# A change to a kernel

A Trainium2 kernel in raw Bass for eight cores. Each change is traced through the code before it is run; then its result is given, and at the end why.

## The inputs

From the reference program:

~~~python
kernel_name = 'mk_prb_d1_jaxref_1024_5ec320'
~~~

The reference program's inputs, by name, type and shape, before any split over the cores:

~~~text
L0_attn_x: float32 [4, 4096, 1024]
L0_attn_Wq: float32 [1024, 1024]
L0_attn_Wk: float32 [1024, 1024]
L0_attn_Wv: float32 [1024, 2048]
L0_attn_Wg: float32 [1024, 2048]
L0_attn_Wgk1: float32 [1024, 16]
L0_attn_Wgk2: float32 [16, 1024]
L0_attn_bgk2: float32 [1024]
L0_attn_Wo: float32 [2048, 1024]
L0_attn_rms_w: float32 [512]
L0_ffn_gate_W: float32 [1024, 4]
L0_ffn_gate_b: float32 [4]
L0_ffn_W1: float32 [4, 1024, 1024]
L0_ffn_b1: float32 [4, 1024]
L0_ffn_g1: float32 [4, 1024]
L0_ffn_be1: float32 [4, 1024]
L0_ffn_W2: float32 [4, 1024, 1024]
L0_ffn_b2: float32 [4, 1024]
L0_ffn_g2: float32 [4, 1024]
L0_ffn_be2: float32 [4, 1024]
~~~

## The kernel

This version passes the check below. Parts that the changes do not touch are left out, as marked.

~~~python
import numpy as np
import concourse.bass as bass
import concourse.mybir as mybir
from concourse.bass_utils import run_bass_kernel_spmd
F32 = mybir.dt.float32
BF16 = mybir.dt.bfloat16
ALU = mybir.AluOpType
ACT = mybir.ActivationFunctionType
AXL = mybir.AxisListType
D = 1024
DK = 1024
DV = 2048
H = 4
HDK = DK // H
HDV = DV // H
NE = 4
LR = 16
NDC = D // 128
NKC = DK // 128
NVC = DV // 128
CH = 128
GN = 16.0
LN16 = float(np.log(1.0 / GN))
EPS = 1e-5
class Cfg:
    def __init__(self, ST=1024, NST=2, NPST=2, debug=False, stop_after=None):
        self.ST = ST
        self.NST = NST
        self.NPST = NPST
        self.T = ST * NST
        self.P = ST * NPST
        self.NTC = ST // 128
        self.NBLK = ST // 512
        self.debug = debug
        self.stop_after = stop_after
class Sem:
    def __init__(self, h, name):
        self.h = h
        self.n = 0
        self.name = name
class Prog:
    ENGINES = ("sync", "scalar", "vector", "tensor", "gpsimd")
    def __init__(self):
        self.q = {e: [] for e in self.ENGINES}
    def emit(self, eng, fn, wait=(), inc=None, inck=1):
        wait = tuple((s, v) for (s, v) in wait if v > 0)
        for s, v in wait:
            assert v <= s.n, f"wait on future {s.name}: {v} > {s.n}"
        if inc is not None:
            inc.n += inck
        def run(e, fn=fn, wait=wait, inc=inc, inck=inck):
            for s, v in wait:
                e.wait_ge(s.h, v)
            r = fn(e)
            if inc is not None:
                r.then_inc(inc.h, inck)
        self.q[eng].append(run)
def _rearr(ap):
    return ap.rearrange("(c p) n -> p c n", p=128)
MM_TAGS = []
MM_BIR = {}
def build(cfg: Cfg):
# ... lines 63 to 66 left out
    ST, NTC, NBLK = cfg.ST, cfg.NTC, cfg.NBLK
    NCH = ST // CH
    dt = nc.dram_tensor
    x_tm = dt("x_tm", [cfg.T, D], F32, kind="ExternalInput").ap()
    xp_tm = dt("xp_tm", [cfg.P, D], F32, kind="ExternalInput").ap()
# ... lines 72 to 78 left out
    Wk_p = dt("Wk_p", [D, DK], F32, kind="ExternalInput").ap()
    Wv_p = dt("Wv_p", [D, DV], F32, kind="ExternalInput").ap()
    Wgk1_p = dt("Wgk1_p", [128, NDC * LR], F32, kind="ExternalInput").ap()
    Wgk2_p = dt("Wgk2_p", [LR, DK], F32, kind="ExternalInput").ap()
    bgk2c_p = dt("bgk2c_p", [128, NKC], F32, kind="ExternalInput").ap()
# ... lines 84 to 104 left out
        def dout(nm, shape, dtp):
            dbg[nm] = dt("dbg_" + nm, shape, dtp, kind="ExternalOutput").ap()
# ... lines 107 to 118 left out
    TOP = 224 * 1024 - 64
    arena = nc.alloc_sbuf_tensor("arena", [128, 207 * 1024], mybir.dt.uint8)
    BASE = nc.lookup_mloc(arena).addr
    cur = [BASE]
    offs = {}
    def alloc(name, shape, dtype, at=None):
        nbytes = int(np.prod(shape[1:])) * (2 if dtype == BF16 else 4)
        if at is None:
            a = (cur[0] + 31) // 32 * 32
            cur[0] = a + nbytes
        else:
            a = at
        assert a + nbytes <= TOP, f"SBUF overflow at {name}: {a + nbytes}"
        offs[name] = a
        return nc.alloc_sbuf_tensor_at(name, list(shape), dtype, offset=a)
    s_xn = alloc("s_xn", [128, NDC, ST], BF16)
    s_qg = alloc("s_qg", [128, NKC, ST], BF16)
    s_kd = alloc("s_kd", [128, NKC, ST], BF16)
    s_kgT = alloc("s_kgT", [128, NCH, NKC, 128], BF16)
    s_S = alloc("s_S", [128, NKC, HDV], BF16)
# ... lines 139 to 141 left out
    big0 = (cur[0] + 31) // 32 * 32
# ... lines 143 to 161 left out
    v0 = (cur[0] + 31) // 32 * 32
# ... lines 163 to 169 left out
    si0 = (cur[0] + 31) // 32 * 32
# ... lines 171 to 184 left out
    s_cols = alloc("s_cols", [128, 2, 8, NTC], F32)
    s_mcol = alloc("s_mcol", [128, 2, 4, NTC], F32)
    s_gsc = alloc("s_gsc", [128, 96], F32)
# ... lines 188 to 191 left out
    s_wgk1 = alloc("s_wgk1", [128, NDC, LR], BF16)
    s_gateW = alloc("s_gateW", [128, NDC, NE], BF16)
    s_rms = alloc("s_rms", [128, 4], F32)
    s_bgk = alloc("s_bgk", [128, NKC], F32)
# ... lines 196 to 201 left out
    s_cv = alloc("s_cv", [128, 3], F32)
    assert cur[0] <= BASE + 207 * 1024, f"SBUF arena overflow: {cur[0] - BASE}"
    print("SBUF used:", cur[0] - BASE)
    pa = nc.alloc_psum_tensor("pa", [128, 512], F32)
    pb = nc.alloc_psum_tensor("pb", [128, 512], F32)
    pc_ = nc.alloc_psum_tensor("pc", [128, 512], F32)
    pd = nc.alloc_psum_tensor("pd", [128, 512], F32)
    pf1 = nc.alloc_psum_tensor("pf1", [128, 1024], F32)
    pf2 = nc.alloc_psum_tensor("pf2", [128, 1024], F32)
    sem_ctx = []
    P = Prog()
    def mksem(name):
        cm = nc.semaphore(name)
        h = cm.__enter__()
        sem_ctx.append(cm)
        return Sem(h, name)
    gd = mksem("gd")
# ... lines 219 to 229 left out
    te = mksem("te")
    ve = mksem("ve")
    sc = mksem("sc")
    def slotv(i, c, n):
        return wslot[i][:, :].rearrange("p (c n) -> p c n", n=n)[:, 0:c, :]
    def g_op(fn, wait=()):
        P.emit("gpsimd", fn, wait=wait, inc=pl)
    def g_dma(dst_ap, src_ap, wait=(), sem=None):
        P.emit("gpsimd", lambda e, d=dst_ap, s=src_ap: e.dma_start(out=d, in_=s),
               wait=wait, inc=sem or gd, inck=16)
    def x_dma(dst_ap, src_ap, wait=()):
        P.emit("scalar", lambda e, d=dst_ap, s=src_ap: e.dma_start(out=d, in_=s),
               wait=wait, inc=xd, inck=16)
    def t_dma(dst_ap, src_ap, wait=()):
        P.emit("sync",
               lambda e, d=dst_ap, s=src_ap: e.dma_start(out=d, in_=s, transpose=True),
               wait=wait, inc=tp, inck=16)
    def mm(out, lhsT, rhs, start, stop, wait=(), inc=None):
        import sys as _sys
        tag = _sys._getframe(1).f_lineno
        wdesc = ",".join(f"{s.name}>={v}" for s, v in wait)
        def _do(e, o=out, l=lhsT, r=rhs, st=start, sp=stop, tag=tag, wd=wdesc):
            ret = e.matmul(out=o, lhsT=l, rhs=r, start=st, stop=sp)
            try:
                MM_BIR[ret.ins.name] = (tag, wd)
            except Exception:
                pass
            return ret
        P.emit("tensor", _do, wait=wait, inc=inc)
    def v_op(fn, wait=(), inc=None):
        P.emit("vector", fn, wait=tuple(wait) + ((ve, ve.n),), inc=inc or ve)
    def s_op(fn, wait=(), inc=None):
        P.emit("scalar", fn, wait=tuple(wait) + ((sc, sc.n),), inc=inc or sc)
    wu_i = [0]
    wu_freed = [None, None, None, None]
    def wu_next(dram_ap2d):
        i = wu_i[0] % 4
        wu_i[0] += 1
        r, ncol = dram_ap2d.shape
        w = [wu_freed[i]] if wu_freed[i] is not None else []
        g_dma(slotv(i, r // 128, ncol), _rearr(dram_ap2d), wait=w, sem=gsl[i])
        return i
    def wu_done(i):
        wu_freed[i] = (te, te.n)
    class Rot:
        def __init__(self, banks):
            self.banks = banks
            self.mark = [None] * len(banks)
            self.i = 0
        def next(self):
            b = self.i % len(self.banks)
            self.i += 1
            m = self.mark[b]
            return self.banks[b], ([m] if m is not None else [])
        def done(self, sem):
            b = (self.i - 1) % len(self.banks)
            self.mark[b] = (sem, sem.n)
    rot = Rot([pa, pb])
    rot2 = Rot([pc_, pd, pf2[:, 512:1024]])
# ... lines 289 to 296 left out
    cm = gd.n
    v_op(lambda e: e.memset(s_S[:, :, :], 0.0), wait=[(gd, cm)])
    ones1 = c_or1[0:1, 0:128]
    def stage_A_blk(x_src, t0, blk, cpar, load_w, sq_w=()):
        par = blk % 2
        bsl = s_xt[:, par, :, :]
        xnb = s_xntm[:, par, :, :]
        rows = x_src[t0 + blk * 512: t0 + (blk + 1) * 512, :]
        g_dma(bsl[:, :, :], _rearr(rows), wait=[(gx, gx.n)] + list(load_w), sem=gx)
        gw = gx.n
        q = s_cols[:, cpar]
        for i in range(4):
            tc = blk * 4 + i
            s_op(lambda e, b=bsl, xn=xnb, i=i, tc=tc: e.activation(
                out=xn[:, i, :], in_=b[:, i, :], func=ACT.Square,
                accum_out=s_ssq[:, 2, tc:tc + 1]),
                wait=[(gx, gw), (gd, cm)] +
                     (([(tg[par], tg[par].n)] + list(sq_w)) if i == 0 else []))
            v_op(lambda e, b=bsl, q=q, i=i, tc=tc: e.reduce_sum(
                out=q[:, 0, tc:tc + 1], in_=b[:, i, :], axis=AXL.X),
                wait=[(gx, gw)])
        t = slice(blk * 4, blk * 4 + 4)
        v_op(lambda e, q=q, t=t: e.tensor_scalar(
            out=q[:, 1, t], in0=q[:, 0, t], scalar1=1.0 / D, scalar2=None,
            op0=ALU.mult), wait=[(ve, ve.n)])
        v_op(lambda e, q=q, t=t: e.tensor_tensor(
            out=q[:, 2, t], in0=q[:, 1, t], in1=q[:, 1, t], op=ALU.mult))
        v_op(lambda e, q=q, t=t: e.scalar_tensor_tensor(
            out=q[:, 3, t], in0=s_ssq[:, 2, t], scalar=1.0 / D, in1=q[:, 2, t],
            op0=ALU.mult, op1=ALU.subtract), wait=[(sc, sc.n)])
        s_op(lambda e, q=q, t=t: e.activation(out=q[:, 4, t], in_=q[:, 3, t],
             func=ACT.Ln, bias=s_cv[:, 0:1]), wait=[(ve, ve.n)])
        s_op(lambda e, q=q, t=t: e.activation(out=q[:, 5, t], in_=q[:, 4, t],
             func=ACT.Exp, scale=-0.5))
        v_op(lambda e, q=q, t=t: e.scalar_tensor_tensor(
            out=q[:, 6, t], in0=q[:, 1, t], scalar=-1.0, in1=q[:, 5, t],
            op0=ALU.mult, op1=ALU.mult), wait=[(sc, sc.n)])
        v_op(lambda e, q=q, t=t: e.tensor_scalar(
            out=q[:, 7, t], in0=q[:, 5, t], scalar1=1.0, scalar2=None,
            op0=ALU.add))
        for i in range(4):
            tc = blk * 4 + i
            v_op(lambda e, q=q, i=i, tc=tc, b=bsl, xn=xnb: e.tensor_scalar(
                out=xn[:, i, :], in0=b[:, i, :],
                scalar1=q[:, 5, tc:tc + 1], scalar2=q[:, 6, tc:tc + 1],
                op0=ALU.mult, op1=ALU.add),
                wait=[(ve, ve.n)])
        return (par, xnb, blk, (ve, ve.n))
    def stage_A_xpose(blks, xn_free):
        xnm = []
        first = [xn_free] if xn_free is not None else []
        for par, xnb, blk, am in blks:
            for i in range(4):
                tc = blk * 4 + i
                P.emit("sync",
                       lambda e, tc=tc, i=i, xn=xnb:
                       e.dma_start(out=s_xn[:, :, tc * 128:(tc + 1) * 128],
                                   in_=xn[:, i, :].rearrange("p (c n) -> p c n", n=128),
                                   transpose=True),
                       wait=[am] + first, inc=tg[par], inck=16)
                first = []
            xnm.append((tg[par], tg[par].n))
        return xnm
    def stage_A(x_src, t0, cpar):
        blks = [stage_A_blk(x_src, t0, blk, cpar, ()) for blk in range(NBLK)]
        return stage_A_xpose(blks, None)
    b_done = [None]
    g_marks = [[]]
    wu_pref = [None]
    gtm = [None]
    wfm_pending = [None]
    def load_B_smalls(smalls, gate):
        wgk1d, wgk2d, bgk2d = smalls
        pre = [(gd, gd.n), (te, te.n), (sc, sc.n)]
        g_dma(s_wgk1[:, :, :],
              wgk1d.rearrange("p (c n) -> p c n", n=LR), wait=pre)
        g_dma(s_wgk2[:, :, :], wgk2d.rearrange("k (c n) -> k c n", n=128))
        g_dma(s_bgk[:, :], bgk2d)
        if gate:
            g_dma(s_gateW[:, :, :],
                  gateW.rearrange("p (c n) -> p c n", n=NE))
        return gd.n
    def stage_B(gw, gate, xnm, epar=0, stop=None, mid=None):
        if stop == "Bs":
            return None, None
        if gate:
            for tc in range(NTC):
                for dc in range(NDC):
                    mm(pf2[:, tc * 4:(tc + 1) * 4],
                       s_xn[:, dc, tc * 128:(tc + 1) * 128], s_gateW[:, dc, :],
                       start=(dc == 0), stop=False,
                       wait=[(gd, gw), xnm[tc // 4]] if dc == 0 else [])
                mm(pf2[:, tc * 4:(tc + 1) * 4], ones1, s_gateb[:, :],
                   start=False, stop=True, inc=te if tc == NTC - 1 else None)
            gtm[0] = (te, te.n)
        for blk in range(NBLK):
            ps, w0 = rot.next()
            for dc in range(NDC):
                mm(ps[0:16, :], s_wgk1[:, dc, :],
                   s_xn[:, dc, blk * 512:(blk + 1) * 512],
                   start=(dc == 0), stop=(dc == NDC - 1),
                   wait=(w0 + [(gd, gw), xnm[blk]]) if dc == 0 else [],
                   inc=te if dc == NDC - 1 else None)
            v_op(lambda e, ps=ps, blk=blk: e.tensor_copy(
                out=s_gk1[:, blk * 512:(blk + 1) * 512], in_=ps[0:16, :]),
                wait=[(te, te.n)])
            rot.done(ve)
        if stop == "B0":
            return None, None
        for kc in range(NKC):
            for blk in range(NBLK):
                ps, w0 = rot.next()
                bsl = slice(blk * 512, (blk + 1) * 512)
                mm(ps[:, :], s_wgk2[:, kc, :], s_gk1[:, bsl], start=True,
                   stop=True,
                   wait=w0 + ([(ve, ve.n)] if kc == 0 and blk == 0 else []),
                   inc=te)
                s_op(lambda e, ps=ps, kc=kc, bsl=bsl: e.activation(
                    out=s_sg[:, kc, bsl], in_=ps[:, :], func=ACT.Sigmoid,
                    bias=s_bgk[:, kc:kc + 1]),
                    wait=[(te, te.n)] + ([(gd, gw)] if kc == 0 and blk == 0 else []))
                rot.done(sc)
        if gate:
# ... lines 420 to 423 left out
            def gsl_(i):
                return g[:, i:st4:4]
# ... lines 426 to 451 left out
            s_op(lambda e: e.activation(out=g[:, 0:st4], in_=g[:, 0:st4],
                 func=ACT.Exp), wait=[(ve, ve.n)])
            s_op(lambda e: e.activation(out=g[:, st4 + 40:st4 + 40 + NTC],
                 in_=g[:, st4 + 40:st4 + 40 + NTC], func=ACT.Exp))
# ... lines 456 to 470 left out
            for tc in range(NTC):
                v_op(lambda e, tc=tc: e.tensor_scalar(
                    out=s_wc[:, tc, :], in0=g[:, tc * 4:(tc + 1) * 4],
                    scalar1=g[:, st4 + 48 + tc:st4 + 49 + tc], scalar2=None,
                    op0=ALU.mult), wait=[(ve, ve.n)])
            wfm_pending[0] = (ve, ve.n)
        if mid is not None:
# ... lines 478 to 480 left out
        for hf in range(2):
            s_op(lambda e, hf=hf: e.activation(
                out=s_bb[:, hf * 4:(hf + 1) * 4, :], in_=s_sg[:, hf * 4:(hf + 1) * 4, :],
                func=ACT.Ln),
                wait=[(xd, xd.n), (ve, ve.n)] if hf == 0 else [])
            lnm = sc.n
            for kc in range(hf * 4, (hf + 1) * 4):
                for c in range(NCH):
                    v_op(lambda e, kc=kc, c=c: e.tensor_tensor_scan(
                        out=s_bb[:, kc, c * 128:(c + 1) * 128],
                        data0=c_os[:, :], data1=s_bb[:, kc, c * 128:(c + 1) * 128],
                        initial=0.0, op0=ALU.mult, op1=ALU.add),
                        wait=[(sc, lnm)] if (kc == hf * 4 and c == 0) else [])
            bbok_h = ve.n
            s_op(lambda e, hf=hf: e.activation(
                out=s_Em[:, hf * 4:(hf + 1) * 4, :], in_=s_bb[:, hf * 4:(hf + 1) * 4, :],
                func=ACT.Exp, scale=-1.0 / GN),
                wait=[(ve, bbok_h)] + ([(te, te.n), (tp, tp.n)] if hf == 0 else []))
            emms.append((sc, sc.n))
            s_op(lambda e, hf=hf: e.activation(
# ... lines 501 to 503 left out
        for hf in range(2):
# ... lines 505 to 509 left out
        return eqms, emms
    def proj_fm(dst, Wd, gate_sb, eq_marks, jb_ok=None):
        first = True
        firstjb = [jb_ok] if jb_ok else []
# ... lines 514 to 521 left out
        for blk in range(NBLK):
            bsl = slice(blk * 512, (blk + 1) * 512)
            for kc in range(NKC):
# ... lines 525 to 527 left out
                for dc in range(NDC):
                    mm(ps[:, :],
                       slotv(slot, NDC, 512)[:, dc, k2 * 128:(k2 + 1) * 128],
                       s_xn[:, dc, bsl], start=(dc == 0), stop=(dc == NDC - 1),
                       wait=(w0 + [(gsl[slot], gws[half])] +
                             ([(ve, ve.n)] if first else [])) if dc == 0 else [],
                       inc=te if dc == NDC - 1 else None)
# ... lines 535 to 547 left out
                v_op(lambda e, jb=jb, kc=kc, bsl=bsl: e.tensor_tensor(
                    out=dst[:, kc, bsl], in0=jb, in1=gate_sb[:, kc, bsl],
                    op=ALU.mult), wait=[(sc, sc.n)])
                jbtt[hj] = (ve, ve.n)
            bmarks.append((ve, ve.n))
        wu_done(slots[0])
        wu_done(slots[1])
        return bmarks
    def proj_tm(dst, Wd, act, vm, pre_slot=None, ev_w=(), ded=None):
        first = True
        evw = list(ev_w)
        for q4 in range(4):
# ... lines 560 to 567 left out
            for tc in range(NTC):
                ps, w0 = rot.next()
                for dc in range(NDC):
                    mm(ps[:, :], s_xn[:, dc, tc * 128:(tc + 1) * 128],
                       wview[:, dc, :],
                       start=(dc == 0), stop=(dc == NDC - 1),
                       wait=(w0 + [gwait] +
                             ([vm] if first else [])) if dc == 0 else [],
                       inc=te if dc == NDC - 1 else None)
# ... lines 577 to 582 left out
                else:
                    s_op(lambda e, ps=ps, tc=tc, q4=q4: e.activation(
                        out=dst[:, tc, q4 * 512:(q4 + 1) * 512], in_=ps[:, :],
                        func=act), wait=[(te, te.n)] + evw)
                    evw = []
                    rot.done(sc)
            if slot is not None:
                wu_done(slot)
    def stage_C(prefix, eq_marks, em_marks, pre=(None, None),
                ded=(None, None), epar=0):
        vm = (te, te.n)
        proj_tm(s_v, Wv_p if prefix else Wv, None, vm, pre_slot=pre[0],
                ded=ded[0])
        if not prefix:
            proj_tm(s_silu, Wg, ACT.Silu, vm, pre_slot=pre[1],
                    ev_w=g_marks[0], ded=ded[1])
        qbm = None
        if not prefix:
            qbm = proj_fm(s_qg, Wq, s_Eq, eq_marks, jb_ok=eq_marks[1])
        kbm = proj_fm(s_kd, Wk_p if prefix else Wk, s_Em, em_marks,
                      jb_ok=None if not prefix else eq_marks[1])
        tpms = []
        for kc in range(NKC):
            prev_tp = tp.n
            for c in range(NCH):
                v_op(lambda e, kc=kc, c=c: e.tensor_scalar(
                    out=s_kgs[:, c * 128:(c + 1) * 128],
                    in0=s_kd[:, kc, c * 128:(c + 1) * 128],
                    scalar1=s_eb[:, epar, kc, c:c + 1], scalar2=None,
                    op0=ALU.mult),
                    wait=[(ve, ve.n), (tp, prev_tp)] +
                         ([eq_marks[1], (tg[0], tg[0].n), (tg[1], tg[1].n)]
                          if (kc == 0 and c == 0) else []))
            t_dma(s_kgT[:, :, kc, :],
                  s_kgs[:, 0:NCH * 128].rearrange("p (c n) -> p c n", n=128),
                  wait=[(ve, ve.n), (te, te.n), (sc, sc.n)])
            tpms.append((tp, tp.n))
        return tpms, qbm, kbm
    def stage_DE(prefix, tpms, qbm=None, kbm=None, epar=0):
        tp0 = tp.n
        xd0 = xd.n
# ... lines 624 to 647 left out
        def diag_build(c):
            for r in range(NKC):
                w0 = [] if dg_te[r] is None else [dg_te[r]]
                if c == 0 and r == 0:
                    w0 = w0 + [(sc, ebm)]
                v_op(lambda e, r=r, c=c: e.tensor_scalar(
                    out=s_diag[:, r, :], in0=c_idb[:, :],
                    scalar1=s_eb[:, epar, r, c:c + 1],
                    scalar2=None, op0=ALU.mult), wait=w0)
            return ve.n
        dgv = diag_build(0)
        for c in range(NCH):
            if not prefix:
                for h in range(H):
                    for k in range(2):
# ... lines 663 to 670 left out
                        mm(pf2[:, h * 128:(h + 1) * 128],
                           s_kd[:, kc, c * 128:(c + 1) * 128],
                           s_qg[:, kc, c * 128:(c + 1) * 128],
                           start=(k == 0), stop=(k == 1), wait=w0,
                           inc=te if k == 1 else None)
                atm = te.n
# ... lines 677 to 684 left out
                for h in range(H):
# ... lines 686 to 689 left out
                    mm(po[:, :], s_AT[:, h, :], s_v[:, c, h * 512:(h + 1) * 512],
                       start=True, stop=False, wait=w0)
                    for k in range(2):
                        kc = 2 * h + k
# ... lines 694 to 697 left out
                    v_op(lambda e, po=po, h=h: e.tensor_copy(
                        out=s_ogc[:, h * 512:(h + 1) * 512], in_=po[:, :]),
                        wait=[(te, teo)] + ([tpms[-1]] if (c == 0 and h == 0)
                                            else []))
                    rot.done(ve)
# ... lines 703 to 708 left out
            def state_rows(c=c):
                nonlocal scpy, dgv
                for r in range(NKC):
                    pS, w2 = rot2.next()
                    mm(pS[:, :], s_diag[:, r, :], s_S[:, r, :], start=True,
                       stop=False, wait=w2 + ([(ve, dgv)] if r == 0 else []))
                    mm(pS[:, :], s_kgT[:, c, r, :],
                       s_v[:, c, (r // 2) * 512:(r // 2 + 1) * 512],
                       start=False, stop=True,
                       wait=[tpms[r]] if c == 0 else [], inc=te)
                    dg_te[r] = (te, te.n)
                    s_op(lambda e, pS=pS, r=r: e.activation(
# ... lines 721 to 728 left out
            if not prefix:
# ... lines 730 to 737 left out
                for h in range(H):
                    v_op(lambda e, h=h: e.tensor_scalar(
                        out=s_ogc[:, h * 512:(h + 1) * 512],
                        in0=s_ogc[:, h * 512:(h + 1) * 512],
                        scalar1=s_gsc[:, 84 + h:85 + h], scalar2=None,
                        op0=ALU.mult), wait=[(sc, scm)] if h == 0 else [])
                    v_op(lambda e, h=h, c=c: e.tensor_tensor(
                        out=s_ogc[:, h * 512:(h + 1) * 512],
# ... lines 746 to 760 left out
                for q in range(4):
                    for vci in range(4):
                        vc = q * 4 + vci
                        for dmh in range(2):
# ... lines 765 to 773 left out
                            mm(pf1[:, dmh * 512:(dmh + 1) * 512], s_ogf[:, vc, :],
                               slotv(slots[q], 4, 1024)[:, vci,
                                                        dmh * 512:(dmh + 1) * 512],
                               start=(vc == 0), stop=(vc == 15), wait=w0,
                               inc=te if (vc == 15 and dmh == 1) else None)
                wom = (te, te.n)
                v_op(lambda e, c=c: e.tensor_copy(out=s_attn[:, c, :],
                     in_=pf1[:, :]), wait=[wom])
                f1m = (ve, ve.n)
                state_rows()
# ... lines 784 to 786 left out
    def ln_cols(par, wcol, prev_colread):
        q = s_mcol[:, par, :, :]
        v_op(lambda e, q=q, par=par: e.tensor_tensor(
            out=q[:, 0, :], in0=s_scol[:, par, :, 0], in1=s_scol[:, par, :, 1],
            op=ALU.add), wait=[(sc, sc.n)])
        scolread = (ve, ve.n)
        v_op(lambda e, q=q: e.tensor_scalar(out=q[:, 0, :], in0=q[:, 0, :],
# ... lines 794 to 800 left out
        s_op(lambda e, q=q: e.activation(out=q[:, 2, :], in_=q[:, 1, :],
             func=ACT.Ln, bias=s_cv[:, 0:1]), wait=[(ve, ve.n)])
        s_op(lambda e, q=q: e.activation(out=q[:, 2, :], in_=q[:, 2, :],
             func=ACT.Exp, scale=-0.5))
        if wcol is not None:
            for tc in range(NTC):
                v_op(lambda e, q=q, tc=tc: e.tensor_scalar(
                    out=q[:, 2, tc:tc + 1], in0=q[:, 2, tc:tc + 1],
                    scalar1=s_wc[:, tc, wcol:wcol + 1], scalar2=None,
                    op0=ALU.mult), wait=[(sc, sc.n)])
        v_op(lambda e, q=q: e.scalar_tensor_tensor(
            out=q[:, 3, :], in0=q[:, 0, :], scalar=-1.0, in1=q[:, 2, :],
            op0=ALU.mult, op1=ALU.mult), wait=[(sc, sc.n), (ve, ve.n)])
        return scolread, ssqread, (ve, ve.n)
    def z_phase(srcv, dstv, slot_a, slot_b, brow, par, evac_gate, first_w,
# ... lines 816 to 818 left out
        for tc in range(NTC):
            for half in range(2):
# ... lines 821 to 823 left out
                for dc in range(NDC):
# ... lines 825 to 829 left out
                    mm(ps[:, :], srcv[:, dc, tc * 128:(tc + 1) * 128],
                       slotv(slot, NDC, 512)[:, dc, :],
                       start=(dc == 0), stop=False, wait=w1_)
                mm(ps[:, :], ones1, brow[0:1, half * 512:(half + 1) * 512],
                   start=False, stop=True, inc=te)
# ... lines 835 to 847 left out
            s_op(lambda e, tc=tc: e.activation(out=s_jb[:, :], in_=dstv[:, tc, :],
                 func=ACT.Square, accum_out=s_ssq[:, par, tc:tc + 1]), wait=w3)
            evms.append((sc, sc.n))
        wu_done(slot_a)
        wu_done(slot_b)
        return evms, (te, te.n)
    def apply1(e, zv, hv, par, relu_gate, p2gate, p3gate):
        marks = []
        p2m = p3m = None
        for tc in range(NTC):
# ... lines 858 to 860 left out
            v_op(lambda e_, tc=tc, zv=zv: e_.tensor_scalar(
                out=zv[:, tc, :], in0=zv[:, tc, :],
                scalar1=s_mcol[:, par, 2, tc:tc + 1],
                scalar2=s_mcol[:, par, 3, tc:tc + 1],
                op0=ALU.mult, op1=ALU.add), wait=w1_)
            w2_ = [p2gate] if (tc == 0 and p2gate is not None) else []
            v_op(lambda e_, tc=tc, zv=zv: e_.tensor_tensor(
                out=zv[:, tc, :], in0=zv[:, tc, :], in1=s_bc1[:, :],
                op=ALU.mult), wait=w2_)
            if tc == NTC - 1:
                p2m = (ve, ve.n)
            w3_ = [p3gate] if (tc == 0 and p3gate is not None) else []
            v_op(lambda e_, tc=tc, zv=zv: e_.tensor_tensor(
                out=zv[:, tc, :], in0=zv[:, tc, :], in1=s_bc2[:, :],
                op=ALU.add), wait=w3_)
            if tc == NTC - 1:
                p3m = (ve, ve.n)
# ... lines 878 to 883 left out
    def apply2_mix(e, zv, par, p2gate):
        marks = []
        p2m = None
        for tc in range(NTC):
# ... lines 888 to 890 left out
            v_op(lambda e_, tc=tc, zv=zv: e_.tensor_scalar(
                out=zv[:, tc, :], in0=zv[:, tc, :],
                scalar1=s_mcol[:, par, 2, tc:tc + 1],
                scalar2=s_mcol[:, par, 3, tc:tc + 1],
                op0=ALU.mult, op1=ALU.add), wait=w1_)
            w2_ = [p2gate] if (tc == 0 and p2gate is not None) else []
            v_op(lambda e_, tc=tc, zv=zv: e_.tensor_tensor(
                out=zv[:, tc, :], in0=zv[:, tc, :], in1=s_bc1[:, :],
                op=ALU.mult), wait=w2_)
            if tc == NTC - 1:
                p2m = (ve, ve.n)
# ... lines 902 to 906 left out
    def stage_F(side=None):
        for tc in range(NTC):
            P.emit("tensor", lambda e, tc=tc: e.transpose(
                out=pf1[0:4, 0:128], in_=s_wc[:, tc, :], identity=c_idf[:, :]),
                wait=([wfm_pending[0]] if tc == 0 else []) + [(ve, ve.n)], inc=te)
            v_op(lambda e, tc=tc: e.tensor_copy(out=s_wfm[0:4, tc, :],
                 in_=pf1[0:4, 0:128]), wait=[(te, te.n)])
        g_dma(s_be2[:, :], be2r[:, :], wait=[(te, te.n), (gd, gd.n)])
        be2m = gd.n
        for tc in range(NTC):
            for half in range(2):
                ps, w0 = rot.next()
                mm(ps[:, :], s_wfm[0:4, tc, :],
                   s_be2[0:4, half * 512:(half + 1) * 512],
                   start=True, stop=True,
                   wait=w0 + ([(gd, be2m)]
                              if tc == 0 and half == 0 else []), inc=te)
                v_op(lambda e, ps=ps: e.tensor_copy(out=s_jb[:, 0:512],
# ... lines 925 to 943 left out
        def prepare(pi):
# ... lines 945 to 948 left out
            if kind == "z1":
                ra = s_rb[0:1, 0:1024] if par == 0 else s_rb2[0:1, :]
                g_dma(ra, b1r[e:e + 1, :], sem=gbr2[par], wait=[(te, te.n)])
                sa = wu_next(W1[e, :, 0:512])
                sb = wu_next(W1[e, :, 512:1024])
            else:
                ra = (s_rb[0:1, 1024:2048] if par == 0 else
                      s_diag[0:1, :, :].rearrange("p a b -> p (a b)")[0:1, 0:1024])
                g_dma(ra, b2r[e:e + 1, :], sem=gbr2[par], wait=[(te, te.n)])
                sa = wu_next(W2[e, :, 0:512])
                sb = wu_next(W2[e, :, 512:1024])
# ... lines 960 to 1012 left out
        for pi, (kind, e) in enumerate(phases):
            prepare(pi)
            prepare(pi + 1)
            emit_phase(pi)
            if kind == "z1" and e == 0:
                emit_tail("z1", 0)
            elif kind == "z2":
                if e + 1 < NE:
                    emit_tail("z1", e + 1)
                emit_tail("z2", e)
            if side is not None:
                side(pi)
    def stage_G(t0, cpar):
        gxm = [None, None]
        for tc in range(NTC):
            sl = tc % 2
            rows = x_tm[t0 + tc * 128: t0 + (tc + 1) * 128, :]
            x_dma(s_gx[:, sl, :].rearrange("p (c n) -> p c n", n=D),
                  rows.rearrange("(c p) n -> p c n", p=128),
                  wait=([gxm[sl]] if gxm[sl] else
                        [(te, te.n), (ve, ve.n), (sc, sc.n)]))
            s_op(lambda e, tc=tc: e.activation(
                out=s_cf[:, :], in_=s_attn[:, tc, :], func=ACT.Identity,
                bias=s_cols[:, cpar, 6, tc:tc + 1]),
                wait=[(ve, ve.n)])
            v_op(lambda e, sl=sl, tc=tc: e.scalar_tensor_tensor(
                out=s_jf[:, :], in0=s_gx[:, sl, :],
                scalar=s_cols[:, cpar, 7, tc:tc + 1],
                in1=s_cf[:, :], op0=ALU.mult, op1=ALU.add),
                wait=[(xd, xd.n), (ve, ve.n), (sc, sc.n)])
            gxm[sl] = (ve, ve.n)
            x_dma(out_d[t0 + tc * 128: t0 + (tc + 1) * 128, :], s_jf[:, :],
                  wait=[(ve, ve.n)])
        g_marks[0] = [(ve, ve.n), (xd, xd.n)]
    stop = cfg.stop_after
    stop_st = 0
    if stop and "@" in stop:
        stop, sst = stop.split("@")
        stop_st = int(sst)
    cpar_of = {}
    gi = 0
    for st in range(cfg.NPST):
        cpar_of[("p", st)] = gi % 2
        gi += 1
    for st in range(cfg.NST):
        cpar_of[("m", st)] = gi % 2
        gi += 1
    xnm = stage_A(xp_tm, 0, cpar_of[("p", 0)])
    pend_pDE = [None]
    def emit_pend_pDE():
        if pend_pDE[0] is not None:
            stage_DE(True, pend_pDE[0][0], epar=pend_pDE[0][1])
            pend_pDE[0] = None
    for st in range(cfg.NPST):
        cpar = cpar_of[("p", st)]
        pv = wu_next(Wv_p[:, 0:512])
        gw_ = load_B_smalls((Wgk1_p, Wgk2_p, bgk2c_p), gate=False)
        r_ = stage_B(gw_, gate=False, xnm=xnm, epar=cpar)
        eqm, emm = r_
        tpms, qbm_, kbm_ = stage_C(True, eqm, emm, pre=(pv, None), epar=cpar)
        sqw = [(ve, ve.n)]
        if st + 1 < cfg.NPST:
            nsrc, nt0, ncp = xp_tm, (st + 1) * ST, cpar_of[("p", st + 1)]
        else:
            nsrc, nt0, ncp = x_tm, 0, cpar_of[("m", 0)]
        blks = [stage_A_blk(nsrc, nt0, b, ncp, (), sq_w=sqw)
                for b in range(NBLK)]
        xnm = stage_A_xpose(blks, (te, te.n))
        stage_DE(True, tpms, epar=cpar)
    pend_G = [None]
    def emit_pend_G():
        emit_pend_pDE()
        if pend_G[0] is not None:
            stage_G(*pend_G[0])
            pend_G[0] = None
    for st in range(cfg.NST):
        t0 = st * ST
        cpar = cpar_of[("m", st)]
        if wu_pref[0] is not None:
            dedv = wu_pref[0]
            wu_pref[0] = None
            pv = pg2 = None
        else:
            dedv = (None, None)
            pv = wu_next(Wv[:, 0:512])
            pg2 = wu_next(Wg[:, 0:512])
        gw_ = load_B_smalls((Wgk1, Wgk2, bgk2c), gate=True)
        if stop == "A" and st >= stop_st:
            break
        r_ = stage_B(gw_, gate=True, xnm=xnm,
                     stop=stop if (stop in ("Bw1", "Bw2", "Bw3", "Bs", "B0", "B1",
                                            "B2", "B3", "B4") and st >= stop_st)
                     else None, mid=emit_pend_G, epar=cpar)
        if stop in ("B", "Bw1", "Bw2", "Bw3", "Bs", "B0", "B1", "B2", "B3", "B4") \
                and st >= stop_st:
            break
        eqm, emm = r_
        tpms, qbm_, kbm_ = stage_C(False, eqm, emm, pre=(pv, pg2), ded=dedv,
                                   epar=cpar)
        if stop == "C" and st >= stop_st:
            break
        stage_DE(False, tpms, qbm_, kbm_, epar=cpar)
        if stop == "D" and st >= stop_st:
            break
        side = None
        if st + 1 < cfg.NST:
            demark = [(te, te.n), (ve, ve.n)]
            nt0, ncp = (st + 1) * ST, cpar_of[("m", st + 1)]
            nA = [None, None]
            xnm_n = [None]
            a0 = [None]
            def side(pi, demark=demark, nt0=nt0, ncp=ncp, nA=nA, xnm_n=xnm_n,
                     a0=a0):
                if pi == 1:
                    nA[0] = stage_A_blk(x_tm, nt0, 0, ncp, demark)
                    a0[0] = [(ve, ve.n), (sc, sc.n), (te, te.n)]
                elif pi == 3:
                    if NBLK > 1:
                        nA[1] = stage_A_blk(x_tm, nt0, 1, ncp, demark)
                    g_dma(s_w4[:, :, :], _rearr(Wv[:, 0:512]),
                          wait=a0[0], sem=gs4)
                elif pi == 5:
                    xnm_n[0] = stage_A_xpose(nA[:NBLK], (te, te.n))
                    g_dma(s_w5[:, :, :], _rearr(Wg[:, 0:512]),
                          wait=[(tg[0], tg[0].n), (te, te.n)], sem=gs5)
                    wu_pref[0] = ((s_w4, (gs4, gs4.n)),
                                  (s_w5, (gs5, gs5.n)))
# ... lines 1140 to 1146 left out
    if cfg.debug:
# ... lines 1148 to 1174 left out
        first = True
        for nm, ap in pairs:
            if nm in dbg and nm in valid:
                x_dma(dbg[nm], ap, wait=allw if first else [])
                first = False
    P.emit("sync", lambda e: e.nop(),
           wait=[(xd, xd.n), (gd, gd.n), (tp, tp.n), (gx, gx.n), (gbc, gbc.n),
                 (gbr, gbr.n)] + [(s, s.n) for s in gsl] + [(s, s.n) for s in tg]
                + [(s, s.n) for s in gbr2])
    with nc.Block() as block:
        @block.sync
        def _(eng):
            for f in P.q["sync"]:
                f(eng)
        @block.scalar
        def _(eng):
            for f in P.q["scalar"]:
                f(eng)
        @block.vector
        def _(eng):
            for f in P.q["vector"]:
                f(eng)
        @block.tensor
        def _(eng):
            for f in P.q["tensor"]:
                f(eng)
        @block.gpsimd
        def _(eng):
            for f in P.q["gpsimd"]:
                f(eng)
    for cm in sem_ctx:
        cm.__exit__(None, None, None)
    return nc
def _consts():
    import ml_dtypes
    identf = np.eye(128, dtype=np.float32)
    identb = np.eye(128).astype(ml_dtypes.bfloat16)
    maskU = np.triu(np.ones((128, 128), dtype=np.float32))
    onesrow = np.ones((1, 512), dtype=ml_dtypes.bfloat16)
    onescan = np.ones((128, 128), dtype=np.float32)
    cvals = np.zeros((128, 3), np.float32)
    cvals[:, 0] = EPS
    cvals[:, 1] = LN16
    cvals[:, 2] = 1.0
    return identf, identb, maskU, onesrow, onescan, cvals
def _pk(w):
    n = w.shape[1]
    return np.ascontiguousarray(
        w.reshape(NDC, 128, n).transpose(1, 0, 2).reshape(128, NDC * n))
def make_inputs(core, cfg, inp):
    x = np.asarray(inp["L0_attn_x"])
    b, hh = core // 2, core % 2
    T = cfg.T
# ... lines 1228 to 1237 left out
    def bc(a):
        return np.ascontiguousarray(np.broadcast_to(a[:, None, :], (NE, 128, D)))
# ... lines 1240 to 1275 left out
def kernel(**inp):
    cfg = Cfg()
    nc = build(cfg)
    in_maps = [make_inputs(c, cfg, inp) for c in range(8)]
    res = run_bass_kernel_spmd(nc, in_maps, core_ids=list(range(8)))
    out = np.empty((4, 4096, D), np.float32)
    for c in range(8):
        b, hh = c // 2, c % 2
        out[b, hh * cfg.T:(hh + 1) * cfg.T, :] = res.results[c]["out"]
    return out
~~~

## The check

Each version is built for the chip and then run in the instruction-level simulator with its race detector on. The run must end, and the outputs must be finite and agree with the reference within bounds. A version can fail by a data race, a semaphore race, a deadlock, NaN or inf, wrong values, a read of memory that it has not written, or a refusal by the build. The simulator fills memory that was never written with NaN and refuses most reads of bytes that still belong to an earlier tile.

## Change 1, to the kernel above

~~~diff
--- before.py
+++ after.py
@@ -360,6 +360,307 @@
     def stage_A(x_src, t0, cpar):
         blks = [stage_A_blk(x_src, t0, blk, cpar, ()) for blk in range(NBLK)]
         return stage_A_xpose(blks, None)
+    def V(fn, wait=()):
+        P.emit("vector", fn, wait=wait, inc=ve)
+        return (ve, ve.n)
+    def A(fn, wait=()):
+        P.emit("scalar", fn, wait=wait, inc=sc)
+        return (sc, sc.n)
+    def SPX(dst, src_ap, wait, sem):
+        P.emit("sync",
+               lambda e, d=dst, s=src_ap: e.dma_start(out=d, in_=s, transpose=True),
+               wait=wait, inc=sem, inck=16)
+        return (sem, sem.n)
+    def stage_P():
+        NB = cfg.P // 512
+        NCK = cfg.P // 128
+        p_wk = alloc("p_wk", [128, NDC, DK], BF16, at=offs["s_xn"])
+        p_x = alloc("p_x", [128, 4, D], F32, at=offs["s_qg"])
+        p_xT = alloc("p_xT", [128, 2, NDC, 512], BF16, at=offs["s_kd"])
+        p_kd = alloc("p_kd", [128, 2, 4, NKC, 128], BF16, at=offs["s_kgT"])
+        p_L = alloc("p_L", [128, 2, NKC, 512], F32, at=big0)
+        p_wv = alloc("p_wv", [128, H, NDC, HDV], BF16, at=big0)
+        p_xtm = alloc("p_xtm", [128, NCK, D], BF16, at=offs["s_w0"])
+        p_kdT = alloc("p_kdT", [128, NCK, DK], BF16, at=v0)
+        p_MT = alloc("p_MT", [128, NDC, DK], BF16, at=si0)
+        p_E = alloc("p_E", [128, NKC, 512], BF16, at=si0 + 16384)
+        p_gk1 = alloc("p_gk1", [16, 512], BF16, at=si0 + 24576)
+        p_wgk2 = alloc("p_wgk2", [16, NKC, 128], BF16, at=si0 + 24576 + 1024)
+        p_ones = alloc("p_ones", [128, 512], F32, at=si0 + 24576 + 3072)
+        xs = [mksem(f"px{i}") for i in range(4)]
+        pw = mksem("pw")
+        pwv = [mksem(f"pwv{i}") for i in range(H)]
+        xts = [mksem(f"pxt{i}") for i in range(2)]
+        kts = [mksem(f"pkt{i}") for i in range(2)]
+        order = [b * 4 + i for b in reversed(range(NB)) for i in range(4)]
+        nrm_tok = {}
+        x_tok = {}
+        def load_x(n):
+            c = order[n]
+            sl = n % 4
+            w = [nrm_tok[order[n - 4]]] if n >= 4 else []
+            g_dma(p_x[:, sl, :], xp_tm[c * 128:(c + 1) * 128, :], wait=w, sem=xs[sl])
+            x_tok[c] = (xs[sl], xs[sl].n)
+        for n in range(4):
+            load_x(n)
+        g_dma(s_wgk1[:, :, :], Wgk1_p.rearrange("p (c n) -> p c n", n=LR), sem=pw)
+        g_dma(p_wgk2[:, :, :], Wgk2_p.rearrange("k (c n) -> k c n", n=128), sem=pw)
+        g_dma(s_bgk[:, :], bgk2c_p, sem=pw)
+        pwn = (pw, pw.n)
+        pwk = mksem("pwk")
+        g_dma(p_wk[:, :, :], _rearr(Wk_p), sem=pwk)
+        pwkn = (pwk, pwk.n)
+        st_bn = s_mcol[:, :, :, :].rearrange("p a b c -> p (a b c)")
+        mv = s_cols[:, 0].rearrange("p a b -> p (a b)")
+        rs = s_cols[:, 1].rearrange("p a b -> p (a b)")
+        nbg = s_gsc[:, 0:8]
+        carry = s_gsc[:, 8:16]
+        nb = s_gsc[:, 16:32]
+        cst = [(gd, cm)]
+        tk_nbg = V(lambda e: e.tensor_scalar(out=nbg, in0=s_bgk[:, :], scalar1=-1.0,
+                                             scalar2=None, op0=ALU.mult), wait=[pwn])
+        tk_ones = V(lambda e: e.memset(p_ones[:, :], 1.0))
+        xT_tok = {}
+        k_te = {}
+        def LN(b):
+            cs = [b * 4 + i for i in range(4)]
+            lnt = {}
+            def stats(i):
+                c = cs[i]
+                sl = order.index(c) % 4
+                o = sl * 12
+                V(lambda e: e.bn_stats(out=st_bn[:, o:o + 6], in_=p_x[:, sl, 0:512]),
+                  wait=[x_tok[c]])
+                t = V(lambda e: e.bn_stats(out=st_bn[:, o + 6:o + 12],
+                                           in_=p_x[:, sl, 512:1024]))
+                ta = V(lambda e: e.bn_aggr(out=mv[:, 2 * c:2 * c + 2],
+                                           in_=st_bn[:, o:o + 12]), wait=[t])
+                A(lambda e: e.activation(out=rs[:, c:c + 1], in_=mv[:, 2 * c + 1:2 * c + 2],
+                                         func=ACT.Ln, bias=s_cv[:, 0:1]), wait=[ta] + cst)
+                t2 = A(lambda e: e.activation(out=rs[:, c:c + 1], in_=rs[:, c:c + 1],
+                                              func=ACT.Exp, scale=-0.5), wait=[(sc, sc.n)])
+                lnt[i] = (ta, t2)
+            def norm(i):
+                c = cs[i]
+                sl = order.index(c) % 4
+                ta, t2 = lnt[i]
+                t = V(lambda e: e.scalar_tensor_tensor(
+                    out=rs[:, 16 + c:17 + c], in0=mv[:, 2 * c:2 * c + 1], scalar=-1.0,
+                    in1=rs[:, c:c + 1], op0=ALU.mult, op1=ALU.mult), wait=[t2, ta])
+                nrm_tok[c] = A(lambda e: e.activation(
+                    out=p_xtm[:, c, :], in_=p_x[:, sl, :], func=ACT.Identity,
+                    scale=rs[:, c:c + 1], bias=rs[:, 16 + c:17 + c]), wait=[t, x_tok[c]])
+            stats(0)
+            stats(1)
+            norm(0)
+            stats(2)
+            norm(1)
+            stats(3)
+            norm(2)
+            norm(3)
+        def XP(b):
+            cs = [b * 4 + i for i in range(4)]
+            par = b % 2
+            w0 = [k_te[b + 2]] if b + 2 in k_te else []
+            w0 = w0 + [(xts[par], xts[par].n)]
+            for i in range(4):
+                c = cs[i]
+                SPX(p_xT[:, par, :, i * 128:(i + 1) * 128],
+                    p_xtm[:, c, :].rearrange("p (c n) -> p c n", n=128),
+                    [nrm_tok[c]] + w0, xts[par])
+                w0 = []
+            xT_tok[b] = (xts[par], xts[par].n)
+        def after_ln_loads(b):
+            n0 = (NB - 1 - b) * 4 + 4
+            for n in range(n0, min(n0 + 4, NCK)):
+                load_x(n)
+        rg = Rot([pc_, pd])
+        rk = Rot([pa, pb])
+        L_tok = {}
+        def gk(b):
+            par = b % 2
+            ps, w0 = rg.next()
+            for dc in range(NDC):
+                mm(ps[0:16, :], s_wgk1[:, dc, :], p_xT[:, par, dc, :],
+                   start=(dc == 0), stop=(dc == NDC - 1),
+                   wait=(w0 + [pwn, xT_tok[b]]) if dc == 0 else [],
+                   inc=te if dc == NDC - 1 else None)
+            t1 = V(lambda e, ps=ps: e.tensor_copy(out=p_gk1[:, :], in_=ps[0:16, :]),
+                   wait=[(te, te.n)])
+            rg.done(ve)
+            evs = []
+            for kc in range(NKC):
+                ps, w0 = rg.next()
+                mm(ps[:, :], p_wgk2[:, kc, :], p_gk1[:, :], start=True, stop=True,
+                   wait=w0 + [t1], inc=te)
+                evs.append(A(lambda e, ps=ps, kc=kc: e.activation(
+                    out=p_L[:, par, kc, :], in_=ps[:, :], func=ACT.Exp, scale=-1.0,
+                    bias=nbg[:, kc:kc + 1]), wait=[(te, te.n), tk_nbg]))
+                rg.done(sc)
+            lt = []
+            for hf in range(2):
+                lt.append(A(lambda e, hf=hf: e.activation(
+                    out=p_L[:, par, hf * 4:hf * 4 + 4, :],
+                    in_=p_L[:, par, hf * 4:hf * 4 + 4, :], func=ACT.Ln,
+                    bias=s_cv[:, 2:3]), wait=[evs[hf * 4 + 3]]))
+            L_tok[b] = lt
+        E_tok = {}
+        nb_tok = {}
+        kd_tok = {}
+        def scan(b):
+            par = b % 2
+            for kc in range(NKC):
+                t = V(lambda e, kc=kc: e.tensor_tensor_scan(
+                    out=p_L[:, par, kc, :], data0=p_ones[:, :], data1=p_L[:, par, kc, :],
+                    initial=0.0, op0=ALU.mult, op1=ALU.add),
+                    wait=[L_tok[b][kc // 4], tk_ones])
+            last = p_L[:, par, :, 511:512].rearrange("p a b -> p (a b)")
+            if b == NB - 1:
+                t = V(lambda e: e.tensor_copy(out=carry, in_=last), wait=[t])
+            else:
+                t = V(lambda e: e.tensor_tensor(out=carry, in0=carry, in1=last, op=ALU.add),
+                      wait=[t])
+            nb_tok[b] = V(lambda e: e.tensor_scalar(
+                out=nb[:, par * 8:par * 8 + 8], in0=carry, scalar1=-1.0 / GN,
+                scalar2=None, op0=ALU.mult),
+                wait=[t] + ([E_tok[b + 2][-1]] if b + 2 in E_tok else []))
+        def E(b):
+            par = b % 2
+            E_tok[b] = []
+            for kc in range(NKC):
+                E_tok[b].append(A(lambda e, kc=kc: e.activation(
+                    out=p_E[:, kc, :], in_=p_L[:, par, kc, :], func=ACT.Exp,
+                    scale=1.0 / GN, bias=nb[:, par * 8 + kc:par * 8 + kc + 1]),
+                    wait=[nb_tok[b]] + ([kd_tok[b + 1][kc]] if b + 1 in kd_tok else [])))
+        kdT_tok = {}
+        def K(b):
+            par = b % 2
+            kd_tok[b] = []
+            for kc in range(NKC):
+                ps, w0 = rk.next()
+                for dc in range(NDC):
+                    mm(ps[:, :], p_wk[:, dc, kc * 128:(kc + 1) * 128], p_xT[:, par, dc, :],
+                       start=(dc == 0), stop=(dc == NDC - 1),
+                       wait=(w0 + [pwkn, xT_tok[b]]) if dc == 0 else [],
+                       inc=te if dc == NDC - 1 else None)
+                tv = V(lambda e, ps=ps, kc=kc: e.tensor_tensor(
+                    out=p_kd[:, par, :, kc, :],
+                    in0=ps[:, :].rearrange("p (c n) -> p c n", n=128),
+                    in1=p_E[:, kc, :].rearrange("p (c n) -> p c n", n=128),
+                    op=ALU.mult),
+                    wait=[(te, te.n), E_tok[b][kc]] +
+                    ([kdT_tok[b + 2]] if kc == 0 and b + 2 in kdT_tok else []))
+                kd_tok[b].append(tv)
+                rk.done(ve)
+            k_te[b] = (te, te.n)
+        def KT(b):
+            par = b % 2
+            for i in range(4):
+                c = b * 4 + i
+                SPX(p_kdT[:, c, :].rearrange("p (c n) -> p c n", n=128),
+                    p_kd[:, par, i, :, :],
+                    [kd_tok[b][-1], (kts[par], kts[par].n)] if i == 0 else [], kts[par])
+            kdT_tok[b] = (kts[par], kts[par].n)
+        mb0 = [pf1[:, 0:512], pf1[:, 512:1024], pf2[:, 0:512], pf2[:, 512:1024]]
+        mb1 = [pa, pb, pc_, pd]
+        def M(p, banks, blks, first, last, w):
+            j, q = p // 2, p % 2
+            for b in blks:
+                for i in range(4):
+                    c = b * 4 + i
+                    for u in range(4):
+                        ci = q * 4 + u
+                        fin = last and b == blks[-1] and i == 3
+                        ww = []
+                        if i == 0 and u == 0:
+                            ww = [kdT_tok[b]]
+                            if b == blks[0]:
+                                ww = ww + list(w)
+                        mm(banks[u][:, :], p_xtm[:, c, ci * 128:(ci + 1) * 128],
+                           p_kdT[:, c, j * 512:(j + 1) * 512],
+                           start=(first and b == blks[0] and i == 0), stop=fin,
+                           wait=ww, inc=te if fin else None)
+            out = []
+            if last:
+                for u in range(4):
+                    ci = q * 4 + u
+                    tt = (te, te.n - 3 + u)
+                    f = A if u % 2 == 0 else V
+                    if u % 2 == 0:
+                        out.append(A(lambda e, u=u, ci=ci: e.activation(
+                            out=p_MT[:, ci, j * 512:(j + 1) * 512], in_=banks[u][:, :],
+                            func=ACT.Identity), wait=[tt]))
+                    else:
+                        out.append(V(lambda e, u=u, ci=ci: e.tensor_copy(
+                            out=p_MT[:, ci, j * 512:(j + 1) * 512], in_=banks[u][:, :]),
+                            wait=[tt]))
+            return out
+        LN(3)
+        XP(3)
+        after_ln_loads(3)
+        gk(3)
+        LN(2)
+        XP(2)
+        after_ln_loads(2)
+        scan(3)
+        E(3)
+        gk(2)
+        LN(1)
+        after_ln_loads(1)
+        scan(2)
+        K(3)
+        XP(1)
+        KT(3)
+        E(2)
+        gk(1)
+        LN(0)
+        scan(1)
+        K(2)
+        XP(0)
+        KT(2)
+        E(1)
+        M(0, mb0, [3], True, False, [])
+        gk(0)
+        scan(0)
+        K(1)
+        KT(1)
+        E(0)
+        M(0, mb0, [2], False, False, [])
+        wv_w = [E_tok[0][-1]]
+        for h in range(H):
+            g_dma(p_wv[:, h, :, :], _rearr(Wv_p[:, h * HDV:(h + 1) * HDV]), wait=wv_w,
+                  sem=pwv[h])
+        K(0)
+        KT(0)
+        M(0, mb0, [1], False, False, [])
+        pdone = {"k": (te, te.n), "x": nrm_tok[3]}
+        ev = M(0, mb0, [0], False, True, [])
+        nxt = stage_P_next(pdone)
+        every = list(reversed(range(NB)))
+        ev += M(1, mb1, every, True, True, [rg.mark[0], rg.mark[1], rk.mark[0], rk.mark[1]])
+        ev2 = M(2, mb0, every, True, True, ev[0:4])
+        ev3 = M(3, mb1, every, True, True, ev[4:8])
+        m_done = (te, te.n)
+        def S(kc, bank, w):
+            h = kc // 2
+            for ci in range(NDC):
+                mm(bank[:, :], p_MT[:, ci, kc * 128:(kc + 1) * 128], p_wv[:, h, ci, :],
+                   start=(ci == 0), stop=(ci == NDC - 1),
+                   wait=(list(w) + [(pwv[h], 16)]) if ci == 0 else [],
+                   inc=te if ci == NDC - 1 else None)
+            tt = (te, te.n)
+            return A(lambda e: e.activation(out=s_S[:, kc, :], in_=bank[:, :],
+                                            func=ACT.Identity), wait=[tt])
+        sv = [None] * NKC
+        for kc in range(4):
+            sv[kc] = S(kc, mb0[kc], ev2 + ev[4:8])
+        for kc in range(4, NKC):
+            sv[kc] = S(kc, mb0[kc - 4], [sv[kc - 4]] + (ev3 if kc == 4 else []))
+        for r in (rot, rot2):
+            r.mark = [None] * len(r.banks)
+        rot.mark = [ev3[0], ev3[1]]
+        rot2.mark = [ev3[2], ev3[3], sv[7]]
+        return nxt, m_done, sv
     b_done = [None]
     g_marks = [[]]
     wu_pref = [None]
@@ -1057,31 +1358,18 @@
     for st in range(cfg.NST):
         cpar_of[("m", st)] = gi % 2
         gi += 1
-    xnm = stage_A(xp_tm, 0, cpar_of[("p", 0)])
-    pend_pDE = [None]
-    def emit_pend_pDE():
-        if pend_pDE[0] is not None:
-            stage_DE(True, pend_pDE[0][0], epar=pend_pDE[0][1])
-            pend_pDE[0] = None
-    for st in range(cfg.NPST):
-        cpar = cpar_of[("p", st)]
-        pv = wu_next(Wv_p[:, 0:512])
-        gw_ = load_B_smalls((Wgk1_p, Wgk2_p, bgk2c_p), gate=False)
-        r_ = stage_B(gw_, gate=False, xnm=xnm, epar=cpar)
-        eqm, emm = r_
-        tpms, qbm_, kbm_ = stage_C(True, eqm, emm, pre=(pv, None), epar=cpar)
-        sqw = [(ve, ve.n)]
-        if st + 1 < cfg.NPST:
-            nsrc, nt0, ncp = xp_tm, (st + 1) * ST, cpar_of[("p", st + 1)]
-        else:
-            nsrc, nt0, ncp = x_tm, 0, cpar_of[("m", 0)]
-        blks = [stage_A_blk(nsrc, nt0, b, ncp, (), sq_w=sqw)
+    xn_box = [None]
+    def stage_P_next(pdone):
+        ncp = cpar_of[("m", 0)]
+        return [stage_A_blk(x_tm, 0, b, ncp, [pdone["x"], (ve, ve.n)],
+                            sq_w=[pdone["k"], (te, te.n)])
                 for b in range(NBLK)]
-        xnm = stage_A_xpose(blks, (te, te.n))
-        stage_DE(True, tpms, epar=cpar)
+    blks0, m_done, s_ev = stage_P()
+    for i in range(4):
+        wu_freed[i] = m_done
+    xnm = stage_A_xpose(blks0, s_ev[7])
     pend_G = [None]
     def emit_pend_G():
-        emit_pend_pDE()
         if pend_G[0] is not None:
             stage_G(*pend_G[0])
             pend_G[0] = None
~~~

### Trace

1. The hunks in order.
 - Hunk 1 adds helpers `V`, `A`, `SPX`, which wait only on what is passed. It adds `stage_P` with eleven overlay buffers at `s_xn`, `s_qg`, `s_kd`, `s_kgT`, `big0` (twice), `s_w0`, `v0`, `si0`, and 14 semaphores. It uses all eight PSUM banks, and scratch in `s_mcol`, `s_cols`, `s_gsc`.
 - Hunk 2 removes the prefix loop and `emit_pend_pDE`. It calls `stage_P`, which calls `stage_P_next` inside, sets `wu_freed`, and gates the main transposes by `s_ev[7]`.

2. Sizes per partition. `p_wk` is 8·1024·2 = 16384, equal to `s_xn`. `p_x` is 4·1024·4 = 16384, equal to `s_qg`. `p_xT` and `p_kd` are 16384 each, equal to `s_kd` and `s_kgT`. `p_L` and `p_wv` are 32768 each at `big0`. `p_kdT` and `p_xtm` are 32768 each. At `si0`: 16384 + 8192 + 1024 + 2048 + 2048 = 29696. `s_v` takes 32768 by its indexing, and four slots of 8·512·2 give 32768. The allocation lines after `big0`, `v0` and `si0` are left out, so neighbours there cannot be read.

3. Loads. `order` is 12..15, 8..11, 4..7, 0..3, so slot = c % 4. n=0..3 load without wait; n=4 waits `nrm_tok[12]`, n=15 waits `nrm_tok[7]`. `after_ln_loads(3)` gives n0=4, (2) gives 8, (1) gives 12, each after its LN has filled `nrm_tok`. Each `xs[sl]` has one DMA in flight: the next load waits for a norm that waited for the previous count. `pw` has three DMAs, awaited only at 48. Casting loads leave from gpsimd, which the Trainium skill gives as the queue that may cast.

4. LN. Is the missing automatic own-engine wait harmful? `bn_aggr` waits the second `bn_stats`, whose count includes the first. Ln waits `ta`; Exp waits `(sc, sc.n)`; the V product waits `t2`; the norm waits `t`. Reuse of `st_bn` slot o for c=8 after c=12: the V waits `x_tok[8]`, whose DMA waited `nrm_tok[12]`, which follows the aggregate. Ordered. Columns: `mv` to 31, `rs` to 31, `st_bn` to 47, all below 64. Lambdas close over per-call locals of `stats(i)` and `norm(i)`, so late execution sees right values.

5. `XP`. Blocks 3 and 2 use par 1 and 0. XP(1) is emitted after K(3), so `k_te[3]` exists; XP(0) after K(2) likewise. The first transpose holds the sync sequencer for the other three. gk(3)'s reads precede K(3) on the tensor queue, which completes matmuls in order. All transposes are on sync, so there is one transposing stream.

6. `gk`. `p_gk1` rewritten in gk(2): the V waits te of gk(2)'s projection, later than gk(3)'s eight readers. `p_L` par 1 rewritten in gk(1) while E(3) read it on the scalar engine: does a semaphore lie between? gk(1)'s second-stage matmul waits `rg` marks set by gk(2)'s evictions, whose sc counts are above E(3)'s, since E(3) is emitted before gk(2). The exp waits that matmul. The first exp's bank mark is a gk(2) sc count or a V copy; its projection/copy chain also starts behind a gk(2) sc mark. Closed. gk(0) against E(2) has gk(1)'s marks in between.

7. Scan and E. Each scan waits `L_tok` and `tk_ones`; `carry` waits the last scan, whose count is above the previous block's carry and nb ops. `nb` waits E of b+2. Maths: L = ln(1+exp(-z-b)) is minus log-sigmoid; carry sums blocks b..3; E = exp((C − carry)/16) is the decay after token t up to the end. Correct and at most 1. `s_cv` column 2 is 1.0. The `last` view merges a size-1 dimension into a stride-512 one; whether `rearrange` folds that is builder behaviour, and its plain meaning is [128, 8].

8. K and KT. `p_E[:, kc]` is rewritten after `kd_tok[b+1][kc]`. `p_kd` par reuse waits `kdT_tok[b+2]` at kc=0; later V ops sit behind it. Banks pa/pb wait `rk` marks. The operand has one PSUM input and one SBUF input, which is legal. The transpose layout [dk, kc, t] to [t, kc, dk] matches M's `p_kdT[:, c, j*512:...]`.

9. Deadlock by queue. Tensor: gk3, gk2, K3, gk1, K2, M[3], gk0, K1, M[2], K0, M[1], M[0]. Sync: XP3, XP2, XP1, KT3, XP0, KT2, KT1, KT0. XP1 needs K3, which needs E3. Scalar has LN2 before E3, then gk2, LN1, E2; E2 needs V's K3, which needs only E3 and the K3 matmuls. V order is LN1, scan2, K3, gk1 copy, LN0, scan1, K2. M[3] needs KT3, behind XP1 only. E0 needs K1's V, which needs E1. gpsimd: `p_wv` needs E0, then the main x loads. No cycle appears.

10. M. Four separate banks, each started once at block 3, i=0, so the interleaved groups keep their own written bits as the Trainium skill's PSUM page requires. `fin` increments te four times; `te.n - 3 + u` names each bank. M(1) on pa, pb, pc_, pd waits all four Rot marks. M(2) waits `ev[0:4]`, M(3) waits `ev[4:8]`. Scalar and vector evict different banks.

11. S. kc 0..3 reads columns of j=0, written by M(0), M(1); waits `ev2 + ev[4:8]`, and `ev2` lies behind `ev[0:4]`. kc 4 waits `ev3`, which with `ev2` completes j=1. Product kdᵀ·X·Wv uses h = kc//2, as `state_rows` does with `r // 2`. `s_S` was memset by V earlier; the chain through V evictions orders the overwrite. `p_wv` overwrites `p_L` after `E_tok[0][-1]`, the last reader.

12. `stage_P_next`. The load into `s_xt` waits `nrm_tok[3]` and ve; the write to `s_xntm` waits K(0) and te after M(0). Their addresses are left out. The old prefix code loaded `s_xt` waiting only `gx`, during a prefix where `s_qg` is idle, and wrote `s_xntm` after V finished with `s_kd`; an alias with `s_qg`/`s_kd` fits the new waits exactly. `q` is `s_cols[:, 0]` for m0, over finished `mv`; its readers on scalar lie behind `nrm_tok[3]`, ahead of the gx load.

13. Hand-over. The transposes overwrite `p_wk` after `s_ev[7]`, past K(0). `wu_freed` = te after M(3), past the last `p_xtm` read. `load_B_smalls` waits gd, te, sc, past `s_wgk1` and `s_bgk` readers. Gate matmuls write pf2[:, 0:32], last read by sv[6]; `xnm[0]` follows sv[7]. `rot.mark` = ev3[0], ev3[1] for pa, pb; `rot2.mark` = ev3[2], ev3[3], sv[7] for pc_, pd, pf2 upper. Indices start at 0, since the old prefix calls are gone. The parity of m0 stays 0, and `s_eb` is made by the main `stage_B`.

14. No fault was found. The riskiest access is the scalar exp of gk(1) into `p_L` par 1, closed by `w0` from `rg.done(sc)` in gk(2). Residual risk lies in unseen aliases and the `last` view. The forecast is a pass.

Verdict before the run: it passes the check (chance of passing: 82 in 100).

### Result

The version passed the check. It also gave the right result on a Trainium2 chip.

## Why change 1 passed

A near version failed with a data race:

~~~text
RaceCondition: Single-core race (core 0)
WRITE(s_w0_63) without proper synchronization with prior op READ(p_xtm_107) which is PE instruction #433, but this WRITE is only synchronized with PE instructions through #384. The current op is SDMA packets on SWDGE queue 0 (qPoolDynamic) engines 0,1,2,3,4,5,6,7,8,9,10,11,12,13,14,15 (#34 on engine 0).
Prior Instruction I-9197 :  PE Matmult out=[dt.float32@pa_set:[[512, 128], [1, 512]]] in=[dt.bfloat16@p_kdT_108_set:[[16384, 128], [1, 512]], dt.bfloat16@p_xtm_107_set+512:[[16384, 128], [1, 128]]] start_tensor_calc=False stop_tensor_calc=False tile_size=(128, 128) tile_position=(0, 0) 
[cut]
~~~

From that version to this one:

~~~diff
--- before.py
+++ after.py
@@ -1366,4 +1366,6 @@
                 for b in range(NBLK)]
     blks0, m_done, s_ev = stage_P()
+    for i in range(4):
+        wu_freed[i] = m_done
     xnm = stage_A_xpose(blks0, s_ev[7])
     pend_G = [None]
~~~

The easiest place to break was the hand-over of the weight slots. `p_xtm` is laid at `offs["s_w0"]`, and `M` uses it as the stationary operand until `M(3, mb1, ...)`. The removed prefix loop had made the first `wu_next` calls. Now the first are the main loop's `pv = wu_next(Wv[:, 0:512])` and the `Wg` load. `wu_next` waits only on `wu_freed[i]`. That entry starts as `None`, which gives an empty wait list. The passing version sets every entry to `m_done`, which is `(te, te.n)` taken after `M(3)`. A matmul's te increment fires at completion, and the Trainium skill says that matmuls complete in program order, so this mark covers every matmul read of `p_xtm`.

The near version lacks only `for i in range(4): wu_freed[i] = m_done`. Its message names WRITE(s_w0_63) against READ(p_xtm_107) by PE #433, with the write ordered only through #384. The operand offsets fit `M(1)` in bank `pa`: `p_xtm` +512 is chunk c=0, ci=4, and `p_kdT` without an offset is c=0, j=0. The writer is likely that first `wu_next`. The order through #384 likely comes from waits of earlier instructions on the gpsimd queue. The rule comes from the code and the message: a slot load must wait for the last reader of the overlay.

The trace in hindsight. The forecast was right. Step 13 decided it: "`wu_freed` = te after M(3), past the last `p_xtm` read".
Step 1 is false in "eleven overlay buffers": `stage_P` allocates 13.
Step 9 is false in "KT3, behind XP1 only": XP3, XP2 and XP1 all precede it on the sync queue. All three can proceed, so the no-cycle finding stands.
Steps 2, 12 and 13 leaned on left-out layout; step 12 guessed the alias of `s_xt` and `s_xntm`. The near message confirms that `s_w0` and `p_xtm` overlap.
The pass settles for this build the step 7 doubt about the `last` view and the doubt about unseen aliases; the right chip result agrees. No second fault was named.

To carry over. When a change lays a new phase's buffer over rotating weight slots and removes the earlier users, check that each slot's free mark is set to the last reader of the overlay before the first reload, because an unset mark means no wait.
